# A change to a kernel

A Trainium2 kernel in raw Bass. Each change is traced through the code before it is run; then its result is given, and at the end why.

## The inputs

From the reference program:

~~~python
kernel_name = 'mk_adj_resnorm_d2_adj_r2_2effc1'
_drawn_inputs = setup_inputs
def setup_inputs(seed: int=0):
    np.random.seed(seed)
    _w = jnp.asarray
    def _rec_inputs():
        import jax
        import jax.numpy as jnp
        _gk = jax.random.key(seed)
        x = -0.000929 + 1 * jax.random.normal(jax.random.fold_in(_gk, 1), (8192, 64), jnp.float32)
        _w = (1.0 + jnp.arange(8192, dtype=jnp.float32)) ** (-0.5)
        _w = _w / _w.mean()
        _pij = jnp.clip(0.00195312 * _w[:, None] * _w[None, :], 0.0, 1.0)
        _a = jax.random.uniform(jax.random.fold_in(_gk, 2), (8192, 8192)) < _pij
        _a = jnp.logical_or(_a, jnp.eye(8192, dtype=bool))
        _af = _a.astype(jnp.float32)
        _af = _af * jax.random.uniform(jax.random.fold_in(_gk, 3), (8192, 8192), jnp.float32, 0.05, 1)
        adj = _af
        return (x, adj)
    x, adj = _rec_inputs()
    def _L0_gnn_setup():
        import jax, jax.numpy as jnp
        import numpy as np
        P_DROP = 0.1
        key = jax.random.key(seed)
        k1, k2, k3 = jax.random.split(key, 3)
        N, D = (8192, 64)
        x = jax.random.normal(k1, (N, D), dtype=jnp.float32)
        adj = jax.random.uniform(k2, (N, N), dtype=jnp.float32)
        u = jax.random.uniform(k3, (N, D), dtype=jnp.float32)
        return {'x': x, 'adj': adj, 'u': u}
    _L0_gnn_all = _L0_gnn_setup()
    _L0_gnn_in = {k: v for k, v in _L0_gnn_all.items() if k in ('u',)}
    del _L0_gnn_all
    def _L1_gnn_setup():
        import jax, jax.numpy as jnp
        import numpy as np
        N, D_IN, D_OUT = (8192, 64, 64)
        AVG_DEG = 32.0
        L2_EPS = 1e-12
        key = jax.random.key(seed)
        kx, ka, kw, kb = jax.random.split(key, 4)
        X = jax.random.normal(kx, (N, D_IN), dtype=jnp.float32)
        adj = (jax.random.uniform(ka, (N, N)) < AVG_DEG / N).astype(jnp.float32)
        bound = 1.0 / np.sqrt(2 * D_IN)
        W = jax.random.uniform(kw, (2 * D_IN, D_OUT), dtype=jnp.float32, minval=-bound, maxval=bound)
        b = jax.random.uniform(kb, (D_OUT,), dtype=jnp.float32, minval=-bound, maxval=bound)
        return {'X': X, 'adj': adj, 'W': W, 'b': b}
    _L1_gnn_all = _L1_gnn_setup()
    _L1_gnn_in = {k: v for k, v in _L1_gnn_all.items() if k in ('W', 'b')}
    del _L1_gnn_all
    return {'x': x, 'adj': adj, 'L0_gnn_u': _L0_gnn_in['u'], 'L1_gnn_W': _L1_gnn_in['W'], 'L1_gnn_b': _L1_gnn_in['b']}
def setup_inputs(seed=0):
    import zlib
    import numpy as np
    out = dict(_drawn_inputs(seed))
    spreads = {}
    factors = {'L1_gnn_b': 3.594}
    for name, (base, spread) in spreads.items():
        noise = np.random.default_rng([zlib.crc32(name.encode()), seed]).standard_normal(out[name].shape)
        drawn = base * np.exp(spread * noise) if base else spread * noise
        out[name] = jnp.asarray(drawn.astype(out[name].dtype))
    for name, factor in factors.items():
        out[name] = (out[name] * factor).astype(out[name].dtype)
    return out
~~~

## The kernel

This version passes the check below. Parts that the changes do not touch are left out, as marked.

~~~python
from collections import namedtuple
from contextlib import ExitStack
import concourse.bass as bass
from concourse import mybir
N, D, P = 8192, 64, 128
SQ = 32
SQUARES = (P // SQ) * (D // SQ)
BLK = 512
TPB = BLK // P
NB = N // BLK
P_DROP = 0.1
LN_EPS = 1e-5
L2_EPS = 1e-12
SLOTS = 18
KEPT = 12
DEFER = 13
AHEAD = 8
EARLY = {1: 0}
RUN = 2
CHUNKS = 4
HEAD = {1: 1, 2: 4}
EARLY_ROWS = {1: 12, 2: 8}
STAGE = 4
SHORT = 1
W_STEP = 4
TURNED_BY_DVE = range(2, NB - 1)
XU_AFTER = (2, 4, 6)
ROWS_AHEAD = {i for k in EARLY_ROWS for i in range(k + 1, k + 1 + EARLY_ROWS[k])}
def low_half(i):
    return i % 2
def up_halves(k, ev):
    return {"U": (0, 1, 0, 1), "L": (1 - low_half(k),) * TPB, "CU": (1,) * TPB}.get(ev[0], ())
Use = namedtuple("Use", "i j slot loads")
def keep_in_sbuf():
    def stay(i, j):
        return range(i, j + 1 if j < DEFER else NB)
    kept, live = set(), [0] * NB
    for i, j in sorted(((i, j) for i in range(NB) for j in range(i, NB)), key=lambda b: (len(stay(*b)), b)):
        if all(live[s] < KEPT for s in stay(i, j)):
            kept.add((i, j))
            for s in stay(i, j):
                live[s] += 1
    return kept
def spread(*lists):
    at = [((n - n % RUN + 0.5) / len(ls), m, x) for m, ls in enumerate(lists) for n, x in enumerate(ls)]
    return [x for _, _, x in sorted(at, key=lambda e: e[:2])]
def early_rows(k):
    return range(k + 1, k + 1 + EARLY_ROWS.get(k, 0))
def mix(one, two):
    at = [((n + 0.5) / len(ls), m, x) for m, ls in enumerate((one, two)) for n, x in enumerate(ls)]
    return [x for _, _, x in sorted(at, key=lambda e: e[:2])]
# ... lines 52 to 55 left out
    wide = [("U", j) for j in range(k, NB) if (k, j) not in kept]
# ... lines 57 to 71 left out
def closing_order():
    return [NB // 2 - 2, NB // 2 - 1] + list(range(NB // 2 - 3, -1, -1))
def blocks_of(k, ev):
    if ev[0] in "UL":
        return [(k, ev[1])]
    if ev[0] == "E":
        return [(ev[1], ev[2])]
    rows = [i for i in (2 * ev[1], 2 * ev[1] + 1) if i <= ev[2]]
    return [(i, ev[2]) for i in rows] + ([(k, ev[3])] if ev[0] == "CU" else [])
def closing_groups(m):
    return [[(i, j) for i in (2 * m, 2 * m + 1) if i <= j] for j in range(max(DEFER, 2 * m if m < NB // 2 - 1 else NB - 1), NB)]
# ... lines 83 to 86 left out
    order = [b for g in groups for b in g]
# ... lines 88 to 108 left out
def graph_layers_kernel(nc: bass.Bass, x: bass.AP, adj: bass.AP, u: bass.AP, w: bass.AP, b: bass.AP, out: bass.AP):
    fp32 = mybir.dt.float32
    ALU = mybir.AluOpType
    ACT = mybir.ActivationFunctionType
    AX = mybir.AxisListType
    PAIRS = NB // 2
    PT = 2 * TPB
    CT = N // P // CHUNKS
    uses, loads, diag = plan()
    events = [step_events(k) for k in range(NB)]
    order = closing_order()
    step_end, group_end, ahead_end, n = [], [], [], 0
    for k in range(NB):
        for ev in events[k]:
            n += len(blocks_of(k, ev))
# ... lines 124 to 129 left out
        step_end.append(end)
    for m in order:
        n += sum(len(g) for g in closing_groups(m))
        group_end.append(n)
    with ExitStack() as ctx:
        def sb(name, shape):
            return ctx.enter_context(nc.sbuf_tensor(name, shape, fp32))
        def sem(name):
            return ctx.enter_context(nc.semaphore(name))
        adj_slots = sb("adj_slots", [P, SLOTS, TPB, BLK])
        feats = sb("feats", [P, N // P, 2 * D])
        agg2 = sb("agg2", [P, PAIRS, BLK])
        closing_operands = sb("closing_operands", [P, TPB, BLK])
        norm_scratch = sb("norm_scratch", [P, TPB * D])
        ahead_more = sb("ahead_more", [P, BLK])
        agg1 = sb("agg1", [P, BLK])
        stat = sb("stat", [P, 8, PT])
        lead = sb("lead", [P, N // P])
        ident = sb("ident", [P, P])
        ident_two = sb("ident_two", [P, D])
        w_both = sb("w_both", [P, D])
        deg = sb("deg", [P, N // P])
        floor_sq = sb("floor_sq", [P, N // P])
        w_lead = sb("w_lead", [P, D])
        psum = ctx.enter_context(nc.psum_tensor("psum", [P, 8, BLK], fp32))
        UP = [psum[:, 0, :], psum[:, 2, :]]
        LOW = [psum[h * D:(h + 1) * D, 1 + 2 * h, :] for h in range(2)]
        COL = [psum[:, 4, :], psum[:, 5, :]]
        NAT = psum[:, 6, 0:TPB * D]
        Z = [psum[:, 2 * n, :].rearrange("p (t d) -> p t d", d=D) for n in range(2)]
        Z_LAST = [Z[1][:, 0:TPB, :], Z[0][:, TPB:PT, :]]
        AHEAD_OUT = psum[:, 7, :]
        operands = [closing_operands[:, 0:2, :], closing_operands[:, 2:4, :]]
        ahead_homes = [closing_operands[:, n, :] for n in range(TPB)] + [ahead_more[:, :], agg2[:, PAIRS - 1, :]]
        up_ahead = {i: ahead_homes[n // 2][(1 - low_half(i)) * D:(2 - low_half(i)) * D, :]
                    for n, i in enumerate(sorted(ROWS_AHEAD))}
        work = norm_scratch[:, :].rearrange("p (t d) -> p t d", d=D)
        rows_work = [feats[:, n * PT:(n + 1) * PT, 0:D] for n in (0, 1)]
        rows_squares = [feats[:, n * PT:(n + 1) * PT, 0:D] for n in (4, 5)]
        scaled_x1 = [closing_operands[:, 3, :].rearrange("p (t d) -> p t d", d=D) if q == 0 else
                     feats[:, (2 + q % 2) * PT:(3 + q % 2) * PT, 0:D] for q in range(PAIRS)]
        results = [agg2[:, m, :].rearrange("p (t d) -> p t d", d=D) for m in range(PAIRS)]
        x_stage = adj_slots[:, SLOTS - STAGE:SLOTS - STAGE // 2].rearrange("p s t n -> p (s t n)")
        u_stage = adj_slots[:, SLOTS - STAGE // 2:].rearrange("p s t n -> p (s t n)")
        slot_loaded = [sem(f"slot_loaded{s}") for s in range(SLOTS)]
        xu_loaded = [sem(f"xu_loaded{c}") for c in range(CHUNKS)]
        w_loaded = sem("w_loaded")
        w_shifted = sem("w_shifted")
        bias_loaded = sem("bias_loaded")
        diag_ready = sem("diag_ready")
        ones_made = sem("ones_made")
        own_scaled = sem("own_scaled")
        masked = sem("masked")
        xd_ready = sem("xd_ready")
        consts_made = sem("consts_made")
        block_used = sem("block_used")
        up_out = sem("up_out")
        low_out = sem("low_out")
        ahead_out = sem("ahead_out")
        nat_done = sem("nat_done")
        nat_read = sem("nat_read")
        ln_var = sem("ln_var")
        ln_std = sem("ln_std")
        x1_ready = sem("x1_ready")
        col_out = sem("col_out")
        z_done = sem("z_done")
        agg_ready = sem("agg_ready")
        positive = sem("positive")
        sq_ready = sem("sq_ready")
        norm_ready = sem("norm_ready")
        centred = sem("centred")
        squared = sem("squared")
        result_ready = sem("result_ready")
        stored = sem("stored")
        dev_squared = sem("dev_squared")
        own_turned = sem("own_turned")
        inverse_ready = sem("inverse_ready")
        made = sem("made")
        dve_did = sem("dve_did")
        block = ctx.enter_context(nc.Block())
        @block.sync
        def _(sp):
            def load_xu(c):
                part = slice(c * CT * D, (c + 1) * CT * D)
                sp.dma_start(x_stage[:, part], x[:, part]).then_inc(xu_loaded[c], 16)
                sp.dma_start(u_stage[:, part], u[:, part]).then_inc(xu_loaded[c], 16)
            load_xu(0)
            staged = True
            for n, (i, j, slot, used) in enumerate(loads):
                if staged and slot >= SLOTS - STAGE:
                    sp.wait_ge(xd_ready, 2 * CHUNKS)
                    staged = False
                if used:
                    sp.wait_ge(block_used, used)
                sp.dma_start(adj_slots[:, slot], adj[i, j]).then_inc(slot_loaded[slot], 16)
                if n in XU_AFTER:
                    load_xu(1 + XU_AFTER.index(n))
        @block.gpsimd
        def _(pool):
            nc.gpsimd.memset(ident[:, :], 0.0).then_inc(made, 1)
            nc.gpsimd.memset(w_both[:, :], 0.0).then_inc(made, 1)
            nc.gpsimd.memset(agg2[0:D, 0, :], 0.0).then_inc(made, 1)
            pool.wait_ge(made, 3)
            nc.gpsimd.affine_select(out=ident[:, :], in_=ident[:, :], compare_op=ALU.not_equal, fill=1.0,
                                    base=0, pattern=[[-1, P]], channel_multiplier=1).then_inc(made, 1)
            pool.wait_ge(made, 4)
            nc.gpsimd.tensor_tensor(ident_two[:, :], ident[:, 0:D], ident[:, D:2 * D],
                                    ALU.add).then_inc(consts_made, 1)
            for slot, used in diag:
                pool.wait_ge(block_used, used)
                for t in range(TPB):
                    square = adj_slots[:, slot, t, t * P:(t + 1) * P]
                    nc.gpsimd.tensor_tensor(square, square, ident[:, :], ALU.add).then_inc(diag_ready, 1)
            for q in range(PAIRS - 2):
                pool.wait_ge(inverse_ready, q + 1)
                nc.gpsimd.tensor_tensor(results[order[q]], rows_work[q % 2],
                                        stat[:, 6 + q % 2, :].unsqueeze(2).to_broadcast([P, PT, D]),
                                        ALU.mult).then_inc(result_ready, 1)
        @block.scalar
        def _(act):
            for c in range(CHUNKS):
                tiles = slice(c * CT, (c + 1) * CT)
                part = slice(c * CT * D, (c + 1) * CT * D)
                act.wait_ge(masked, c + 1)
                nc.scalar.activation(feats[:, tiles, 1:D],
                                     u_stage[:, part].rearrange("p (t d) -> p t d", d=D)[:, :, 1:D],
                                     ACT.Copy, scale=1.0 / (1.0 - P_DROP)).then_inc(xd_ready, 1)
                nc.scalar.copy(feats[:, tiles, D:2 * D],
                               x_stage[:, part].rearrange("p (t d) -> p t d", d=D)).then_inc(xd_ready, 1)
            flushed = [0]
            begun = set()
            def keep_ahead(i):
                low = slice(low_half(i) * D, (low_half(i) + 1) * D)
                up = slice((1 - low_half(i)) * D, (2 - low_half(i)) * D)
                if i not in begun:
                    begun.add(i)
                    act.wait_ge(block_used, ahead_end[flushed[0]])
                    nc.scalar.copy(up_ahead[i], AHEAD_OUT[up, :]).then_inc(ahead_out, 1)
                    nc.scalar.copy(agg2[low, i // 2, :], AHEAD_OUT[low, :]).then_inc(ahead_out, 1)
                flushed[0] += 1
            def load_weights():
                act.wait_ge(consts_made, 1)
                act.dma_start(w_both[0:D, :], w[D:2 * D, :]).then_inc(w_loaded, 16)
                act.dma_start(w_lead[0:D, :], w[D, :].partition_broadcast(D)).then_inc(w_loaded, 16)
                act.dma_start(w_both[D:2 * D, :], w[0:D, :]).then_inc(w_loaded, 16)
                act.dma_start(w_lead[D:2 * D, :], w[0, :].partition_broadcast(D)).then_inc(w_loaded, 16)
            def load_bias():
                act.wait_ge(w_shifted, 1)
                act.dma_start(w_both[D:D + 1, :], b.unsqueeze(0)).then_inc(bias_loaded, 16)
            def scale_own(q):
                m = order[q]
                act.wait_ge(x1_ready, 2 * m + 2)
                act.wait_ge(nat_read, 2 * (2 * m + 2))
                if q == 0:
                    act.wait_ge(up_out, 2 * (NB - 1))
                elif q < 3:
                    act.wait_ge(block_used, step_end[-1])
                else:
                    act.wait_ge(own_turned, SQUARES * (q - 1))
                for t in range(PT):
                    tile = m * PT + t
                    nc.scalar.activation(scaled_x1[q][:, t, :], feats[:, tile, D:2 * D], ACT.Copy,
                                         scale=deg[:, tile:tile + 1]).then_inc(own_scaled, 1)
            for k in range(NB):
# ... lines 294 to 299 left out
                for ev in events[k]:
                    if ev[0] == "E":
                        keep_ahead(ev[1])
                low = slice(low_half(k) * D, (low_half(k) + 1) * D)
                act.wait_ge(block_used, step_end[k])
                if k >= 1:
                    act.wait_ge(nat_done, k)
                if k in TURNED_BY_DVE:
                    up = slice((1 - low_half(k)) * D, (2 - low_half(k)) * D)
                    nc.scalar.copy(agg1[up, :], UP[k % 2][low, :]).then_inc(up_out, 1)
                    if k not in ROWS_AHEAD:
                        nc.scalar.copy(agg2[low, k // 2, :], LOW[k % 2]).then_inc(low_out, 1)
                else:
                    nc.scalar.copy(agg1[:, :], UP[k % 2]).then_inc(up_out, 2)
                    if k >= 1:
                        nc.scalar.copy(agg2[low, k // 2, :], LOW[k % 2]).then_inc(low_out, 1)
                act.wait_ge(ln_var, k + 1)
                nc.scalar.activation(stat[:, 3, 0:TPB], stat[:, 2, 0:TPB], ACT.Sqrt).then_inc(ln_std, 1)
            def clip_z(q):
                if q >= 2:
                    act.wait_ge(result_ready, q - 1)
                if q < PAIRS - 1:
                    act.wait_ge(z_done, q + 1)
                    nc.scalar.activation(rows_work[q % 2], Z[q % 2], ACT.Relu).then_inc(positive, 1)
                    act.wait_ge(positive, q + 1)
                    nc.scalar.activation(rows_squares[q % 2], rows_work[q % 2], ACT.Square).then_inc(squared, 1)
                else:
                    for par in range(2):
                        act.wait_ge(z_done, q + 1 + par)
                        nc.scalar.activation(rows_work[q % 2][:, par * TPB:(par + 1) * TPB, :], Z_LAST[par],
                                             ACT.Relu).then_inc(positive, 1)
            def root_of_norm(q):
                act.wait_ge(sq_ready, 2 * q + 1)
                nc.scalar.activation(stat[:, 1, :], stat[:, 0, :], ACT.Sqrt).then_inc(norm_ready, 1)
            def square_deviation(q):
                act.wait_ge(centred, q + 1)
                nc.scalar.activation(rows_squares[q % 2], rows_work[q % 2], ACT.Square).then_inc(dev_squared, 1)
            def root_of_variance(q):
                act.wait_ge(sq_ready, 2 * q + 2)
                nc.scalar.activation(stat[:, 5, :], stat[:, 4, :], ACT.Sqrt).then_inc(norm_ready, 1)
            def store(q):
                act.wait_ge(result_ready, q + 1)
                act.dma_start(out[:, order[q] * PT * D:(order[q] + 1) * PT * D],
                              agg2[:, order[q], :]).then_inc(stored, 16)
            scale_own(1)
            scale_own(2)
            clip_z(0)
            for q in range(1, PAIRS - 1):
                root_of_norm(q - 1)
                clip_z(q)
                square_deviation(q - 1)
                root_of_variance(q - 1)
                if q >= 2:
                    store(q - 2)
                if q + 2 < PAIRS:
                    scale_own(q + 2)
            root_of_norm(PAIRS - 2)
            square_deviation(PAIRS - 2)
            root_of_variance(PAIRS - 2)
            store(PAIRS - 3)
            clip_z(PAIRS - 1)
            root_of_norm(PAIRS - 1)
            square_deviation(PAIRS - 1)
            store(PAIRS - 2)
            root_of_variance(PAIRS - 1)
            store(PAIRS - 1)
            act.wait_ge(stored, 16 * PAIRS)
        @block.vector
        def _(dve):
            did = [0]
            def then(ins):
                did[0] += 1
                ins.then_inc(dve_did, 1)
                dve.wait_ge(dve_did, did[0])
            def wide(a, t):
                return a.unsqueeze(2).to_broadcast([P, t, D])
            def mask(c):
                part = slice(c * CT * D, (c + 1) * CT * D)
                dve.wait_ge(xu_loaded[c], 32)
                then(nc.vector.scalar_tensor_tensor(out=u_stage[:, part], in0=u_stage[:, part], scalar=P_DROP,
                                                    in1=x_stage[:, part], op0=ALU.is_ge, op1=ALU.mult))
                kept = u_stage[:, part].rearrange("p (t d) -> p t d", d=D)
                nc.vector.tensor_tensor(kept[:, :, 1:D], kept[:, :, 1:D],
                                        kept[:, :, 0].unsqueeze(2).to_broadcast([P, CT, D - 1]),
                                        ALU.subtract).then_inc(masked, 1)
            grouped = [0]
            def shift_weights():
                dve.wait_ge(consts_made, 1)
                dve.wait_ge(w_loaded, 4 * 16)
                nc.vector.tensor_tensor(w_both[:, :], w_both[:, :], w_lead[:, :],
                                        ALU.subtract).then_inc(w_shifted, 1)
            def centre_and_square(h, sq, total, t):
                then(nc.vector.tensor_reduce(total, h, AX.X, ALU.add))
                then(nc.vector.scalar_tensor_tensor(out=h, in0=wide(total, t), scalar=-1.0 / D, in1=h,
                                                    op0=ALU.mult, op1=ALU.add))
                then(nc.vector.tensor_tensor(sq, h, h, ALU.mult))
                then(nc.vector.tensor_reduce(total, sq, AX.X, ALU.add))
            def norm_rows(k):
# ... lines 398 to 408 left out
                nc.vector.tensor_tensor(h[:, :, 1:D], agg[:, :, 1:D], feats[:, tiles, D + 1:2 * D],
                                        ALU.add).then_inc(nat_read, 1)
                nc.vector.tensor_scalar(deg[:, tiles], agg[:, :, 0], 1.0, 1.0, ALU.add, ALU.max).then_inc(nat_read, 1)
                dve.wait_ge(nat_read, 2 * (k + 1))
                then(nc.vector.tensor_copy(h[:, :, 0], feats[:, tiles, D]))
                centre_and_square(h, feats[:, tiles, D:2 * D], stat[:, 0, 0:TPB], TPB)
                then(nc.vector.memset(feats[:, tiles, D:D + 1], 1.0))
                nc.vector.tensor_scalar(stat[:, 2, 0:TPB], stat[:, 0, 0:TPB], 1.0 / D, LN_EPS, ALU.mult,
                                        ALU.add).then_inc(ln_var, 1)
                dve.wait_ge(ln_std, k + 1)
                then(nc.vector.reciprocal(stat[:, 5, 0:TPB], stat[:, 3, 0:TPB]))
                then(nc.vector.tensor_tensor(lead[:, tiles], h[:, :, 0], stat[:, 5, 0:TPB], ALU.mult))
                nc.vector.tensor_tensor(feats[:, tiles, D + 1:2 * D], h[:, :, 1:D],
                                        stat[:, 5, 0:TPB].unsqueeze(2).to_broadcast([P, TPB, D - 1]),
                                        ALU.mult).then_inc(x1_ready, 1)
                then(nc.vector.tensor_scalar(floor_sq[:, tiles], deg[:, tiles], L2_EPS, None, ALU.mult))
                then(nc.vector.tensor_tensor(floor_sq[:, tiles], floor_sq[:, tiles], floor_sq[:, tiles], ALU.mult))
            def add_column(m, j):
# ... lines 427 to 436 left out
                nc.vector.tensor_tensor(agg2[0:top, m, :], COL[g % 2][0:top, :], agg2[0:top, m, :],
                                        ALU.add).then_inc(col_out, 1)
                grouped[0] += 1
            flushed = [0]
            begun = set()
            def add_ahead(i):
                low = slice(low_half(i) * D, (low_half(i) + 1) * D)
                up = slice((1 - low_half(i)) * D, (2 - low_half(i)) * D)
                if i in begun:
                    dve.wait_ge(block_used, ahead_end[flushed[0]])
                    dve.wait_ge(ahead_out, 2 * flushed[0])
                    nc.vector.tensor_tensor(up_ahead[i], AHEAD_OUT[up, :], up_ahead[i],
                                            ALU.add).then_inc(ahead_out, 1)
                    nc.vector.tensor_tensor(agg2[low, i // 2, :], AHEAD_OUT[low, :], agg2[low, i // 2, :],
                                            ALU.add).then_inc(ahead_out, 1)
                begun.add(i)
                flushed[0] += 1
            def join_ahead(k):
                low = slice(low_half(k) * D, (low_half(k) + 1) * D)
                up = slice((1 - low_half(k)) * D, (2 - low_half(k)) * D)
                dve.wait_ge(block_used, step_end[k])
                dve.wait_ge(nat_done, k)
                dve.wait_ge(ahead_out, 2 * flushed[0])
                nc.vector.tensor_tensor(up_ahead[k], UP[k % 2][up, :], up_ahead[k], ALU.add).then_inc(up_out, 1)
                nc.vector.tensor_tensor(agg2[low, k // 2, :], LOW[k % 2], agg2[low, k // 2, :],
                                        ALU.add).then_inc(low_out, 1)
                dve.wait_ge(up_out, 2 * (k + 1))
                then(nc.vector.tensor_tensor(agg1[up, :], agg1[up, :], up_ahead[k], ALU.add))
            def join_halves(k):
                up = slice((1 - low_half(k)) * D, (2 - low_half(k)) * D)
                dve.wait_ge(block_used, step_end[k])
                dve.wait_ge(up_out, 2 * k + 1)
                nc.vector.tensor_tensor(agg1[up, :], UP[k % 2][up, :], agg1[up, :], ALU.add).then_inc(up_out, 1)
                dve.wait_ge(up_out, 2 * (k + 1))
            def turn_row(k):
                for f in range(2):
                    base = (1 - low_half(k)) * D + f * SQ
                    for part in range(P // SQ):
                        nodes = agg1[base:base + SQ, :].rearrange("p (t n) -> p t n", n=P)
                        done = nc.vector.transpose(work[part * SQ:(part + 1) * SQ, :, f * SQ:(f + 1) * SQ],
                                                   nodes[:, :, part * SQ:(part + 1) * SQ])
                        if f * SQ + SQ < D or part < P // SQ - 1:
                            did[0] += 1
                            done.then_inc(dve_did, 1)
                done.then_inc(nat_done, 1)
                dve.wait_ge(dve_did, did[0])
            nc.vector.memset(feats[:, :, 0:1], 1.0).then_inc(ones_made, 1)
            def turn_own(q, squares):
                dve.wait_ge(own_scaled, PT * (q + 1))
                if q >= 2:
                    dve.wait_ge(z_done, q - 1)
                own = operands[q % 2][D:2 * D].rearrange("p a (t n) -> p (a t) n", n=P)
                for n in squares:
                    f, part = n % 2, n // 2
                    nc.vector.transpose(own[f * SQ:(f + 1) * SQ, :, part * SQ:(part + 1) * SQ],
                                        scaled_x1[q][part * SQ:(part + 1) * SQ, :, f * SQ:(f + 1) * SQ]
                                        ).then_inc(own_turned, 1)
            mask(0)
            for k in range(NB):
                for e, ev in enumerate(events[k]):
                    if e == EARLY.get(k, 1) and k >= 1:
                        norm_rows(k - 1)
                        if k == NB - 1:
                            turn_own(0, range(SQUARES))
                    if ev[0] in ("C", "CU"):
                        add_column(ev[1], ev[2])
                    elif ev[0] == "E":
                        add_ahead(ev[1])
                    if k == 0 and e in XU_AFTER:
                        mask(1 + XU_AFTER.index(e))
                if k == W_STEP + 2:
# ... lines 508 to 510 left out
                elif k in TURNED_BY_DVE:
                    join_halves(k)
            norm_rows(NB - 1)
            def norm_of_rows(q):
                rows, squares = rows_work[q % 2], rows_squares[q % 2]
                if q < PAIRS - 1:
                    dve.wait_ge(squared, q + 1)
                else:
                    for par in range(2):
                        half = slice(par * TPB, (par + 1) * TPB)
                        dve.wait_ge(positive, q + 1 + par)
                        then(nc.vector.tensor_tensor(squares[:, half, :], rows[:, half, :], rows[:, half, :],
                                                     ALU.mult))
                then(nc.vector.tensor_reduce(stat[:, 0, :], squares, AX.X, ALU.add))
                nc.vector.tensor_tensor(stat[:, 0, :], stat[:, 0, :],
                                        floor_sq[:, order[q] * PT:(order[q] + 1) * PT], ALU.max).then_inc(sq_ready, 1)
            def residual(q):
                tiles = slice(order[q] * PT, (order[q] + 1) * PT)
                rows = rows_work[q % 2]
                dve.wait_ge(norm_ready, 2 * q + 1)
                then(nc.vector.reciprocal(stat[:, 2, :], stat[:, 1, :]))
                then(nc.vector.tensor_tensor(rows, rows, wide(stat[:, 2, :], PT), ALU.mult))
                then(nc.vector.tensor_tensor(rows[:, :, 0], rows[:, :, 0], lead[:, tiles], ALU.add))
                then(nc.vector.tensor_tensor(rows[:, :, 1:D], rows[:, :, 1:D], feats[:, tiles, D + 1:2 * D], ALU.add))
                then(nc.vector.tensor_reduce(stat[:, 3, :], rows, AX.X, ALU.add))
                nc.vector.scalar_tensor_tensor(out=rows, in0=wide(stat[:, 3, :], PT), scalar=-1.0 / D,
                                               in1=rows, op0=ALU.mult, op1=ALU.add).then_inc(centred, 1)
            def variance(q):
                dve.wait_ge(dev_squared, q + 1)
                then(nc.vector.tensor_reduce(stat[:, 3, :], rows_squares[q % 2], AX.X, ALU.add))
                nc.vector.tensor_scalar(stat[:, 4, :], stat[:, 3, :], 1.0 / D, LN_EPS, ALU.mult,
                                        ALU.add).then_inc(sq_ready, 1)
            def inverse_deviation(q):
                dve.wait_ge(norm_ready, 2 * q + 2)
                if q >= 2:
                    dve.wait_ge(result_ready, q - 1)
                nc.vector.reciprocal(stat[:, 6 + q % 2, :], stat[:, 5, :]).then_inc(inverse_ready, 1)
            def result(q):
                dve.wait_ge(inverse_ready, q + 1)
                nc.vector.tensor_tensor(results[order[q]], rows_work[q % 2], wide(stat[:, 6 + q % 2, :], PT),
                                        ALU.mult).then_inc(result_ready, 1)
            grouped_in_steps = grouped[0]
            dve.wait_ge(x1_ready, NB)
            dve.wait_ge(block_used, step_end[-1])
            def close_columns(q):
                g, m = grouped[0], order[q]
                dve.wait_ge(block_used, group_end[g])
                dve.wait_ge(col_out, grouped_in_steps)
                dve.wait_ge(low_out, NB - 1)
                if q == 1:
                    dve.wait_ge(own_turned, SQUARES)
                elif q >= 2:
                    dve.wait_ge(z_done, q - 1)
                nc.vector.tensor_tensor(operands[q % 2][0:D, 0, :], COL[g % 2][0:D, :], agg2[0:D, m, :],
                                        ALU.add).then_inc(agg_ready, 1)
                nc.vector.tensor_tensor(operands[q % 2][0:D, 1, :], COL[g % 2][D:2 * D, :],
                                        agg2[D:2 * D, m, :], ALU.add).then_inc(agg_ready, 1)
                grouped[0] += 1
            close_columns(0)
            dve.wait_ge(own_turned, SQUARES)
            turn_own(1, range(SQUARES))
            close_columns(1)
            for q in range(1, PAIRS - 1):
                if q >= 2:
                    close_columns(q)
                norm_of_rows(q - 1)
                turn_own(q + 1, range(0, 1))
                residual(q - 1)
                turn_own(q + 1, range(1, 3))
                variance(q - 1)
                turn_own(q + 1, range(3, 4))
                inverse_deviation(q - 1)
                turn_own(q + 1, range(4, SQUARES))
            norm_of_rows(PAIRS - 2)
            residual(PAIRS - 2)
            close_columns(PAIRS - 1)
            variance(PAIRS - 2)
            norm_of_rows(PAIRS - 1)
            inverse_deviation(PAIRS - 2)
            residual(PAIRS - 1)
            result(PAIRS - 2)
            variance(PAIRS - 1)
            inverse_deviation(PAIRS - 1)
            result(PAIRS - 1)
        @block.tensor
        def _(pe):
            use = iter(uses)
            grouped = [0]
            ahead = [0]
            known = [0]
            def x1_known(j):
                if j >= known[0]:
                    known[0] = j + 1
                    pe.wait_ge(x1_ready, j + 1)
            def arrived(v):
                pe.wait_ge(slot_loaded[v.slot], 16 * v.loads)
                return adj_slots[:, v.slot]
            def up(k, v, halves, seen, todo):
                blk = arrived(v)
                if v.i == 0 and v.j == 0:
                    pe.wait_ge(ones_made, 1)
                if v.i == 0 and v.j % (NB // CHUNKS) == 0:
                    pe.wait_ge(xd_ready, 2 * (v.j // (NB // CHUNKS)) + 2)
                for t, h in enumerate(halves):
                    todo[h] -= 1
                    yield nc.tensor.matmul(UP[k % 2][h * D:(h + 1) * D, :], feats[:, v.j * TPB + t, 0:D],
                                           blk[:, t, :], start=not seen[h], stop=not todo[h])
                    seen[h] = True
            def column(bank, v, seen, last):
                blk = arrived(v)
                if v.i == v.j:
                    pe.wait_ge(diag_ready, TPB * (v.i + 1))
                h = v.i % 2
                for t in range(TPB):
                    yield nc.tensor.matmul(bank[h * D:(h + 1) * D, :], feats[:, v.j * TPB + t, D:2 * D],
                                           blk[:, t, :], start=not seen[h], stop=last and t == TPB - 1)
                    seen[h] = True
            def turn_back(k):
                pe.wait_ge(up_out, 2 * (k + 1))
                if k >= 1:
                    pe.wait_ge(nat_read, 2 * k)
                else:
                    pe.wait_ge(consts_made, 1)
                for c in range(TPB):
                    for h in range(2):
                        nodes = slice(c * P + h * D, c * P + (h + 1) * D)
                        done = nc.tensor.matmul(NAT[h * D:(h + 1) * D, c * D:(c + 1) * D], agg1[:, nodes],
                                                ident_two[:, :], start=True, stop=True)
                done.then_inc(nat_done, 1)
# ... lines 640 to 697 left out
            def times_w(q):
                last = q == PAIRS - 1
                if not last:
                    pe.wait_ge(agg_ready, 2 * q + 2)
                pe.wait_ge(own_turned, SQUARES * (q + 1))
                if q >= 2:
                    pe.wait_ge(positive, q if last else q - 1)
                for par in range(2):
                    if last:
                        pe.wait_ge(agg_ready, 2 * q + 1 + par)
                    for c in range(TPB):
                        for h in range(2):
                            nodes = slice(c * P + h * D, c * P + (h + 1) * D)
                            z = Z_LAST[par][:, c, :] if last else Z[q % 2][:, par * TPB + c, :]
                            done = nc.tensor.matmul(z[h * D:(h + 1) * D, :], operands[q % 2][:, par, nodes],
                                                    w_both[:, :], start=True, stop=True)
                    if last or par == 1:
                        done.then_inc(z_done, 1)
            pe.wait_ge(ahead_out, 2 * ahead[0])
# ... lines 717 to 719 left out
            for q, m in enumerate(order):
                g = grouped[0]
                if q >= 2:
                    pe.wait_ge(agg_ready, 2 * (q - 1))
                else:
                    pe.wait_ge(col_out, in_steps - 1 + q)
                fresh = [False, False]
                ended = 0
                for pair in closing_groups(m):
                    j = pair[0][1]
                    vs = [next(use) for _ in pair]
                    x1_known(j)
                    runs = [column(COL[g % 2], v, fresh, j == NB - 1) for v in vs]
                    for dones in zip(*runs):
                        pass
                    for done in dones:
                        done.then_inc(block_used, 1)
                    ended += 1
                    if q == 0 and ended == 1:
                        turn_back(NB - 1)
                    if q >= 1 and ended == 1:
                        times_w(q - 1)
                grouped[0] += 1
            times_w(PAIRS - 1)
def kernel(x, adj, L0_gnn_u, L1_gnn_W, L1_gnn_b):
    import numpy as np
    import concourse.bacc as bacc
    from concourse.bass_utils import run_bass_kernel_spmd
    def by_tiles(a):
        return np.ascontiguousarray(np.asarray(a).reshape(N // P, P, D).transpose(1, 0, 2)).reshape(P, -1)
    nc = bacc.Bacc("TRN2", target_bir_lowering=False, num_devices=1)
    arrays = {
        "x": by_tiles(x),
        "adj": np.ascontiguousarray(
            np.asarray(adj).reshape(NB, BLK, NB, TPB, P).transpose(0, 2, 4, 3, 1)),
        "u": by_tiles(L0_gnn_u),
        "w": np.ascontiguousarray(L1_gnn_W),
        "b": np.ascontiguousarray(L1_gnn_b),
    }
    args = [nc.dram_tensor(f"in_{name}", a.shape, mybir.dt.float32, kind="ExternalInput").ap()
            for name, a in arrays.items()]
    out = nc.dram_tensor("out", (P, N // P * D), mybir.dt.float32, kind="ExternalOutput").ap()
    graph_layers_kernel(nc, *args, out)
    r = run_bass_kernel_spmd(nc, [{f"in_{name}": a for name, a in arrays.items()}], core_ids=[0])
    got = r.results[0]["out"]
    return np.ascontiguousarray(got.reshape(P, N // P, D).transpose(1, 0, 2)).reshape(N, D)
~~~

## The check

Each version is built for the chip and then run in the instruction-level simulator with its race detector on. The run must end, and the outputs must be finite and agree with the reference within bounds. A version can fail by a data race, a semaphore race, a deadlock, NaN or inf, wrong values, a read of memory that it has not written, or a refusal by the build. The simulator fills memory that was never written with NaN and refuses most reads of bytes that still belong to an earlier tile.

## Change 1, to the kernel above

~~~diff
--- before.py
+++ after.py
@@ -143,7 +143,7 @@
         norm_scratch = sb("norm_scratch", [P, TPB * D])
         ahead_more = sb("ahead_more", [P, BLK])
         agg1 = sb("agg1", [P, BLK])
-        stat = sb("stat", [P, 8, PT])
+        stat = sb("stat", [P, 14, PT])
         lead = sb("lead", [P, N // P])
         ident = sb("ident", [P, P])
         ident_two = sb("ident_two", [P, D])
@@ -168,6 +168,8 @@
         rows_squares = [feats[:, n * PT:(n + 1) * PT, 0:D] for n in (4, 5)]
         scaled_x1 = [closing_operands[:, 3, :].rearrange("p (t d) -> p t d", d=D) if q == 0 else
                      feats[:, (2 + q % 2) * PT:(3 + q % 2) * PT, 0:D] for q in range(PAIRS)]
+        NORM_SQ, NORM, INV_NORM, TOTAL, VARIANCE, STD, INV_STD = (
+            [stat[:, 2 * n + par, :] for par in range(2)] for n in range(7))
         results = [agg2[:, m, :].rearrange("p (t d) -> p t d", d=D) for m in range(PAIRS)]
         x_stage = adj_slots[:, SLOTS - STAGE:SLOTS - STAGE // 2].rearrange("p s t n -> p (s t n)")
         u_stage = adj_slots[:, SLOTS - STAGE // 2:].rearrange("p s t n -> p (s t n)")
@@ -195,7 +197,12 @@
         z_done = sem("z_done")
         agg_ready = sem("agg_ready")
         positive = sem("positive")
-        sq_ready = sem("sq_ready")
+        norm_sum_ready = sem("norm_sum_ready")
+        variance_ready = sem("variance_ready")
+        std_ready = sem("std_ready")
+        inverse_norm_ready = sem("inverse_norm_ready")
+        residual_ready = sem("residual_ready")
+        pool_did = sem("pool_did")
         norm_ready = sem("norm_ready")
         centred = sem("centred")
         squared = sem("squared")
@@ -224,6 +231,9 @@
                 sp.dma_start(adj_slots[:, slot], adj[i, j]).then_inc(slot_loaded[slot], 16)
                 if n in XU_AFTER:
                     load_xu(1 + XU_AFTER.index(n))
+            sp.wait_ge(result_ready, PAIRS - 1)
+            sp.dma_start(out[:, order[PAIRS - 2] * PT * D:(order[PAIRS - 2] + 1) * PT * D],
+                         agg2[:, order[PAIRS - 2], :]).then_inc(stored, 16)
         @block.gpsimd
         def _(pool):
             nc.gpsimd.memset(ident[:, :], 0.0).then_inc(made, 1)
@@ -240,11 +250,25 @@
                 for t in range(TPB):
                     square = adj_slots[:, slot, t, t * P:(t + 1) * P]
                     nc.gpsimd.tensor_tensor(square, square, ident[:, :], ALU.add).then_inc(diag_ready, 1)
-            for q in range(PAIRS - 2):
+            def wide(a):
+                return a.unsqueeze(2).to_broadcast([P, PT, D])
+            def residual(q):
+                tiles = slice(order[q] * PT, (order[q] + 1) * PT)
+                rows = rows_work[q % 2]
+                pool.wait_ge(inverse_norm_ready, q + 1)
+                nc.gpsimd.tensor_tensor(rows, rows, wide(INV_NORM[q % 2]), ALU.mult).then_inc(pool_did, 1)
+                pool.wait_ge(pool_did, q + 1)
+                nc.gpsimd.tensor_tensor(rows[:, :, 0], rows[:, :, 0], lead[:, tiles],
+                                        ALU.add).then_inc(residual_ready, 1)
+                nc.gpsimd.tensor_tensor(rows[:, :, 1:D], rows[:, :, 1:D], feats[:, tiles, D + 1:2 * D],
+                                        ALU.add).then_inc(residual_ready, 1)
+            def result(q):
                 pool.wait_ge(inverse_ready, q + 1)
-                nc.gpsimd.tensor_tensor(results[order[q]], rows_work[q % 2],
-                                        stat[:, 6 + q % 2, :].unsqueeze(2).to_broadcast([P, PT, D]),
+                nc.gpsimd.tensor_tensor(results[order[q]], rows_work[q % 2], wide(INV_STD[q % 2]),
                                         ALU.mult).then_inc(result_ready, 1)
+            for q in range(PAIRS - 1):
+                residual(q)
+                result(q)
         @block.scalar
         def _(act):
             for c in range(CHUNKS):
@@ -329,14 +353,14 @@
                         nc.scalar.activation(rows_work[q % 2][:, par * TPB:(par + 1) * TPB, :], Z_LAST[par],
                                              ACT.Relu).then_inc(positive, 1)
             def root_of_norm(q):
-                act.wait_ge(sq_ready, 2 * q + 1)
-                nc.scalar.activation(stat[:, 1, :], stat[:, 0, :], ACT.Sqrt).then_inc(norm_ready, 1)
+                act.wait_ge(norm_sum_ready, q + 1)
+                nc.scalar.activation(NORM[q % 2], NORM_SQ[q % 2], ACT.Sqrt).then_inc(norm_ready, 1)
             def square_deviation(q):
                 act.wait_ge(centred, q + 1)
                 nc.scalar.activation(rows_squares[q % 2], rows_work[q % 2], ACT.Square).then_inc(dev_squared, 1)
             def root_of_variance(q):
-                act.wait_ge(sq_ready, 2 * q + 2)
-                nc.scalar.activation(stat[:, 5, :], stat[:, 4, :], ACT.Sqrt).then_inc(norm_ready, 1)
+                act.wait_ge(variance_ready, q + 1)
+                nc.scalar.activation(STD[q % 2], VARIANCE[q % 2], ACT.Sqrt).then_inc(std_ready, 1)
             def store(q):
                 act.wait_ge(result_ready, q + 1)
                 act.dma_start(out[:, order[q] * PT * D:(order[q] + 1) * PT * D],
@@ -354,13 +378,12 @@
                 if q + 2 < PAIRS:
                     scale_own(q + 2)
             root_of_norm(PAIRS - 2)
-            square_deviation(PAIRS - 2)
-            root_of_variance(PAIRS - 2)
             store(PAIRS - 3)
             clip_z(PAIRS - 1)
             root_of_norm(PAIRS - 1)
+            square_deviation(PAIRS - 2)
             square_deviation(PAIRS - 1)
-            store(PAIRS - 2)
+            root_of_variance(PAIRS - 2)
             root_of_variance(PAIRS - 1)
             store(PAIRS - 1)
             act.wait_ge(stored, 16 * PAIRS)
@@ -521,33 +544,40 @@
                         dve.wait_ge(positive, q + 1 + par)
                         then(nc.vector.tensor_tensor(squares[:, half, :], rows[:, half, :], rows[:, half, :],
                                                      ALU.mult))
-                then(nc.vector.tensor_reduce(stat[:, 0, :], squares, AX.X, ALU.add))
-                nc.vector.tensor_tensor(stat[:, 0, :], stat[:, 0, :],
-                                        floor_sq[:, order[q] * PT:(order[q] + 1) * PT], ALU.max).then_inc(sq_ready, 1)
+                then(nc.vector.tensor_reduce(NORM_SQ[q % 2], squares, AX.X, ALU.add))
+                nc.vector.tensor_tensor(NORM_SQ[q % 2], NORM_SQ[q % 2], floor_sq[:, order[q] * PT:(order[q] + 1) * PT],
+                                        ALU.max).then_inc(norm_sum_ready, 1)
+            def inverse_norm(q):
+                dve.wait_ge(norm_ready, q + 1)
+                nc.vector.reciprocal(INV_NORM[q % 2], NORM[q % 2]).then_inc(inverse_norm_ready, 1)
             def residual(q):
                 tiles = slice(order[q] * PT, (order[q] + 1) * PT)
                 rows = rows_work[q % 2]
-                dve.wait_ge(norm_ready, 2 * q + 1)
-                then(nc.vector.reciprocal(stat[:, 2, :], stat[:, 1, :]))
-                then(nc.vector.tensor_tensor(rows, rows, wide(stat[:, 2, :], PT), ALU.mult))
+                dve.wait_ge(inverse_norm_ready, q + 1)
+                then(nc.vector.tensor_tensor(rows, rows, wide(INV_NORM[q % 2], PT), ALU.mult))
                 then(nc.vector.tensor_tensor(rows[:, :, 0], rows[:, :, 0], lead[:, tiles], ALU.add))
-                then(nc.vector.tensor_tensor(rows[:, :, 1:D], rows[:, :, 1:D], feats[:, tiles, D + 1:2 * D], ALU.add))
-                then(nc.vector.tensor_reduce(stat[:, 3, :], rows, AX.X, ALU.add))
-                nc.vector.scalar_tensor_tensor(out=rows, in0=wide(stat[:, 3, :], PT), scalar=-1.0 / D,
+                nc.vector.tensor_tensor(rows[:, :, 1:D], rows[:, :, 1:D], feats[:, tiles, D + 1:2 * D],
+                                        ALU.add).then_inc(residual_ready, 2)
+            def sum_of_rows(q):
+                dve.wait_ge(residual_ready, 2 * q + 2)
+                then(nc.vector.tensor_reduce(TOTAL[q % 2], rows_work[q % 2], AX.X, ALU.add))
+            def centre(q):
+                rows = rows_work[q % 2]
+                nc.vector.scalar_tensor_tensor(out=rows, in0=wide(TOTAL[q % 2], PT), scalar=-1.0 / D,
                                                in1=rows, op0=ALU.mult, op1=ALU.add).then_inc(centred, 1)
             def variance(q):
                 dve.wait_ge(dev_squared, q + 1)
-                then(nc.vector.tensor_reduce(stat[:, 3, :], rows_squares[q % 2], AX.X, ALU.add))
-                nc.vector.tensor_scalar(stat[:, 4, :], stat[:, 3, :], 1.0 / D, LN_EPS, ALU.mult,
-                                        ALU.add).then_inc(sq_ready, 1)
+                then(nc.vector.tensor_reduce(VARIANCE[q % 2], rows_squares[q % 2], AX.X, ALU.add))
+                nc.vector.tensor_scalar(VARIANCE[q % 2], VARIANCE[q % 2], 1.0 / D, LN_EPS, ALU.mult,
+                                        ALU.add).then_inc(variance_ready, 1)
             def inverse_deviation(q):
-                dve.wait_ge(norm_ready, 2 * q + 2)
+                dve.wait_ge(std_ready, q + 1)
                 if q >= 2:
                     dve.wait_ge(result_ready, q - 1)
-                nc.vector.reciprocal(stat[:, 6 + q % 2, :], stat[:, 5, :]).then_inc(inverse_ready, 1)
+                nc.vector.reciprocal(INV_STD[q % 2], STD[q % 2]).then_inc(inverse_ready, 1)
             def result(q):
                 dve.wait_ge(inverse_ready, q + 1)
-                nc.vector.tensor_tensor(results[order[q]], rows_work[q % 2], wide(stat[:, 6 + q % 2, :], PT),
+                nc.vector.tensor_tensor(results[order[q]], rows_work[q % 2], wide(INV_STD[q % 2], PT),
                                         ALU.mult).then_inc(result_ready, 1)
             grouped_in_steps = grouped[0]
             dve.wait_ge(x1_ready, NB)
@@ -575,21 +605,27 @@
                     close_columns(q)
                 norm_of_rows(q - 1)
                 turn_own(q + 1, range(0, 1))
-                residual(q - 1)
-                turn_own(q + 1, range(1, 3))
+                inverse_norm(q - 1)
+                turn_own(q + 1, range(1, 6))
+                sum_of_rows(q - 1)
+                centre(q - 1)
+                turn_own(q + 1, range(6, 7))
                 variance(q - 1)
-                turn_own(q + 1, range(3, 4))
+                turn_own(q + 1, range(7, SQUARES))
                 inverse_deviation(q - 1)
-                turn_own(q + 1, range(4, SQUARES))
             norm_of_rows(PAIRS - 2)
-            residual(PAIRS - 2)
+            inverse_norm(PAIRS - 2)
             close_columns(PAIRS - 1)
+            sum_of_rows(PAIRS - 2)
+            norm_of_rows(PAIRS - 1)
+            centre(PAIRS - 2)
+            inverse_norm(PAIRS - 1)
+            residual(PAIRS - 1)
+            sum_of_rows(PAIRS - 1)
+            centre(PAIRS - 1)
             variance(PAIRS - 2)
-            norm_of_rows(PAIRS - 1)
+            variance(PAIRS - 1)
             inverse_deviation(PAIRS - 2)
-            residual(PAIRS - 1)
-            result(PAIRS - 2)
-            variance(PAIRS - 1)
             inverse_deviation(PAIRS - 1)
             result(PAIRS - 1)
         @block.tensor
@@ -730,13 +766,12 @@
                     vs = [next(use) for _ in pair]
                     x1_known(j)
                     runs = [column(COL[g % 2], v, fresh, j == NB - 1) for v in vs]
-                    for dones in zip(*runs):
-                        pass
+                    for t, dones in enumerate(zip(*runs)):
+                        if q == 0 and ended == 0 and t == TPB // 2 - 1:
+                            turn_back(NB - 1)
                     for done in dones:
                         done.then_inc(block_used, 1)
                     ended += 1
-                    if q == 0 and ended == 1:
-                        turn_back(NB - 1)
                     if q >= 1 and ended == 1:
                         times_w(q - 1)
                 grouped[0] += 1
~~~

### Trace

1. The hunks, in order.
 - `stat` grows from 8 to 14 rows of PT = 8 fp32.
 - Seven named pairs of rows, by parity, cover rows 0-13.
 - `sq_ready` gives way to `norm_sum_ready` and `variance_ready`; `std_ready`, `inverse_norm_ready`, `residual_ready` and `pool_did` are new.
 - SP gains the store of `order[PAIRS - 2]`, behind `result_ready` 7.
 - Pool now does `residual` and `result` for q = 0..6 (before: only `result`, q = 0..5).
 - ACT: both roots are renamed, the tail is reordered, `store(PAIRS - 2)` goes.
 - DVE: `residual` is split into `inverse_norm`, `residual` (q = 7 only), `sum_of_rows` and `centre`; `result(PAIRS - 2)` goes; `turn_own` ranges move.
 - PE: `turn_back(NB - 1)` moves between matmuls of the first closing pair.

2. Space, per partition: adj_slots 147456, feats 32768, agg2 16384, closing_operands 8192, norm_scratch 1024, ahead_more 2048, agg1 2048, stat 448, lead 256, ident 512, and five of 256 (ident_two, w_both, deg, floor_sq, w_lead) = 1280. The sum is 212416. The Trainium skill's SBUF page gives about 208 KiB (about 212,800 bytes) usable, so about 400 bytes remain.

3. Are rows of `stat` still in use by `norm_rows` when the tail writes? The printed lines use rows 0, 2, 3 and 5 there. DVE waits `x1_ready` NB before the tail, and row 3's reciprocal is held by `then`. The first NORM write by ACT follows `norm_sum_ready` 1. Part of norm_rows is left out. The printed uses close.

4. Reuse of the parity rows, q against q + 2. NORM_SQ: `inverse_norm(q)` waited `norm_ready`, so ACT has read it. NORM: Pool's residual(q) follows `inverse_norm_ready`, and `sum_of_rows(q)` waits for that residual before any later norm sum. INV_NORM: the same `residual_ready` 2q+2 shows that Pool has read it. TOTAL: the centre is complete before `dev_squared`. VARIANCE: `std_ready` q+1 precedes variance(q+2). STD: clip_z(q+2) waits `result_ready` q+1, which follows the reciprocal. INV_STD: `inverse_deviation` waits `result_ready` q-1. All are ordered.

5. Pool residual, q = 0. `inverse_norm_ready` 1 follows norm_sum, which follows `squared` 1, which follows the Relu and its Square. So rows are written and the Square's read is over. The multiply increments `pool_did` to 1, and `pool_did` q+1 holds back both adds. The adds touch columns 0 and 1:64, which are disjoint. At q = 6, `pool_did` reaches 7. All operands are SBUF, as GpSimd needs. `lead` and the feats columns D+1:2D are completed by DVE before the tail.

6. `residual_ready` has two producers: Pool up to 14 and DVE +2 for q = 7. Can DVE's increment meet `sum_of_rows(6)`, which needs 14? No: DVE issues `sum_of_rows(PAIRS - 2)` and waits for 14 before `residual(PAIRS - 1)`. The last wait, 16, can only be met by all.

7. Loop order and deadlock, q = 1: norm_of_rows(0), turn 0, inverse_norm(0), turns 1-5, sum and centre (0), turn 6, variance, turn 7, inverse_deviation. The turns cover 0-7, that is, SQUARES = 8. turn_own(2) needs `own_scaled` 24, made by ACT's opening scale_own(2). At q = 4, turn_own(5) needs scale_own(5), issued in ACT's iteration 3 after `own_turned` 32, which iteration 3's turn_own(4) does not gate. clip_z(4) needs `z_done` 5, from close_columns(4) at the start of DVE's iteration and turns done the trip before. No cycle shows.

8. Tail. DVE: norm_of_rows(6), inverse_norm(6), close_columns(7), sum(6), norm_of_rows(7) on `positive` 8 and 9. ACT: root_of_norm(6), store(5) on `result_ready` 6, clip_z(7), root_of_norm(7) on `norm_sum_ready` 8, then square_deviation(6) on `centred` 7. DVE's centre(6) follows norm_of_rows(7), so ACT reaches square_deviation(6) and then (7) on `centred` 8, which DVE sends before waiting in variance(6). Then variances, roots, inverses. It runs through.

9. PE. With q = 0, ended = 0 and TPB = 4, turn_back is issued after t = 1. It writes NAT in bank 6, while the open sums are in COL bank 4 or 5, so `first_mm` clears nothing of theirs. Its `up_out` 32 and `nat_read` 30 do not depend on this closing pair. closing_groups(6) starts at j = 13, needing x1 14 only. The later j = 15 gets x1 16 after this turn. Closed.

10. `stored`: ACT stores 0..5 and 7, SP stores 6, giving 8 × 16 = 128. The only wait is for 128, so shared increments cannot mislead it.

11. `result_ready` also has two producers now: Pool for 0..6 and DVE for 7. Who can supply the seventh increment that `sp.wait_ge(result_ready, PAIRS - 1)` awaits? Pool's result(6) starts after `inverse_ready` 7. DVE's inverse_deviation(7) requires only `std_ready` 8 and `dve.wait_ge(result_ready, q - 1)`, which is 6. DVE's result(7) requires only `inverse_ready` 8, its own increment. Neither line waits for Pool's result(6).

12. Does another chain order them? clip_z(7) waits `result_ready` 6, which proves results 0..5 only. rows_work[0] and [1], INV_STD[0] and [1], and the agg2 rows of order[6] and order[7] are separate, so no data dependence holds DVE. After value 6, the two multiplies run concurrently, DVE starting one short reciprocal later. The GPSIMD page puts a two-input elementwise op at about half DVE's speed, so DVE's may well finish first.

13. Consequence: value 7 can come from DVE while Pool still writes `results[order[6]]`. SP's DMA then reads agg2 row order[6] early. In the old code, DVE issued result(6) and result(7) itself, with results 0..5 already proven through clip_z(7), so the count was unambiguous. ACT's store(7) waits for 8 and is safe.

14. Weighing: the rest of the change closes. One fault stands: SP's wait at 7 can be met by either of two unordered increments. That is a semaphore race, and the unordered DMA read of agg2 against Pool's write follows from it. The ambiguous wait exists on every schedule, whichever engine finishes first, so the semaphore race is forecast as the first report, with a data race as the alternative label.

Verdict before the run: it fails with a semaphore race (chance of passing: 5 in 100).

### Result

The version failed with a semaphore race.

~~~text
SemaphoreRace: SP (I-704) waits for semaphore $153 result_ready >= 7, which can be met by Pool (I-809) (incremented it to 2), Pool (I-816) (incremented it to 3), Pool (I-823) (incremented it to 4), Pool (I-830) (incremented it to 5), Pool (I-837) (incremented it to 6), Pool (I-844) (incremented it to 7) and also by Pool (I-809) (incremented it to 2), Pool (I-816) (incremented it to 3), Pool (I-823) (incremented it to 4), Pool (I-830) (incremented it to 5), Pool (I-837) (incremented it to 6), DVE (I-2416) (incremented it to 8): on hardware the wait may pass after either.
~~~

## Trying a fix

Steps 11 to 13 found it. SP (I-704) waits for `result_ready` 7; Pool (I-844) is `result(6)`, and DVE (I-2416) is `result(7)`, unordered with it. Giving DVE's result its own semaphore removes the false supplier without making DVE wait for Pool; `store(PAIRS - 1)` must follow that semaphore.

~~~diff
--- before.py
+++ after.py
@@ -208,4 +208,5 @@
         squared = sem("squared")
         result_ready = sem("result_ready")
+        last_result_ready = sem("last_result_ready")
         stored = sem("stored")
         dev_squared = sem("dev_squared")
@@ -363,5 +364,8 @@
                 nc.scalar.activation(STD[q % 2], VARIANCE[q % 2], ACT.Sqrt).then_inc(std_ready, 1)
             def store(q):
-                act.wait_ge(result_ready, q + 1)
+                if q < PAIRS - 1:
+                    act.wait_ge(result_ready, q + 1)
+                else:
+                    act.wait_ge(last_result_ready, 1)
                 act.dma_start(out[:, order[q] * PT * D:(order[q] + 1) * PT * D],
                               agg2[:, order[q], :]).then_inc(stored, 16)
@@ -579,5 +583,5 @@
                 dve.wait_ge(inverse_ready, q + 1)
                 nc.vector.tensor_tensor(results[order[q]], rows_work[q % 2], wide(INV_STD[q % 2], PT),
-                                        ALU.mult).then_inc(result_ready, 1)
+                                        ALU.mult).then_inc(last_result_ready, 1)
             grouped_in_steps = grouped[0]
             dve.wait_ge(x1_ready, NB)
~~~

`result_ready` now rises only through Pool, to 7, so SP's wait proves `result(6)`. No remaining wait needs 8: DVE asks for at most 6, and `store(PAIRS - 1)` takes the new semaphore, raised once by DVE. `stored` still totals 128. One semaphore is added and no SBUF. The residual risk is a data race in the reordered tail or in left-out lines that the first message hid; the printed chains close. Chance of passing: 91 in 100.

The patched version passed the check.

The pass confirms the cause: every increment of `result_ready` now comes from Pool, so SP's wait for 7 proves the store's source is written. The patch cures the fault and gives up one more semaphore, no overlap. Making DVE's `result` wait for `result_ready` 7 would also order the increments, but would hold DVE behind Pool. No data race showed behind the first message. The patched version was not run on a chip.

## Why change 1 failed

For a wait for at least a count, an uncounted increment that could stand in for a counted one is safe only when it is ordered after the wait or after the increments that the wait counted; DVE's was ordered after neither. Before the change DVE issued both last results itself, in queue order, after results 0 to 5 were proven. By the code a chip is exposed: if DVE finished first, SP's DMA could read `agg2[:, order[PAIRS - 2], :]` while Pool still writes it. That outcome is not run.

The trace in hindsight. The forecast was right. Steps 11 to 13 decided it, and they hold. Step 3 rested partly on left-out lines of `norm_rows` and said so. Step 12's guess that DVE "may well finish first" was not borne out in the simulated run, where DVE's increment made the count 8, but the fault does not need it. The patched version's pass under the simulator agrees with the closings of steps 3 to 10.

To carry over. When work or a wait moves to another engine, list for each wait on a count every engine that increments that semaphore, and check that each increment the wait does not count is ordered after the wait or after the increments that it counts.
